# A change to a kernel

A Trainium2 kernel in Tile for eight cores. Each change is traced through the code before it is run; then its result is given, and at the end why.

## The inputs

From the reference program:

~~~python
kernel_name = 'mk_recurrent_d1_jaxref_r8_7eb575'
~~~

The reference program's inputs, by name, type and shape, before any split over the cores:

~~~text
L0_attn_x: bfloat16 [32, 256, 128]
L0_attn_W_q: bfloat16 [128, 128]
L0_attn_b_q: bfloat16 [128]
L0_attn_W_k: bfloat16 [128, 128]
L0_attn_b_k: bfloat16 [128]
L0_attn_W_v: bfloat16 [128, 128]
L0_attn_b_v: bfloat16 [128]
L0_attn_W_o: bfloat16 [128, 128]
L0_attn_b_o: bfloat16 [128]
L0_attn_rel_k_table: bfloat16 [5, 8]
L0_attn_rel_v_table: bfloat16 [5, 8]
L0_ffn_gate_w: bfloat16 [128, 8]
L0_ffn_gate_b: bfloat16 [8]
L0_ffn_w1: bfloat16 [8, 128, 512]
L0_ffn_b1: bfloat16 [8, 512]
L0_ffn_w2: bfloat16 [8, 512, 128]
L0_ffn_b2: bfloat16 [8, 128]
~~~

## The kernel

This version passes the check below.

~~~python
import math
import concourse.bass as bass
import concourse.tile as tile
from concourse import mybir
from concourse.libnrt import PhysicalAddress, get_dma_mask_from_physical, logical_to_physical_core_id
BF = mybir.dt.bfloat16
F32 = mybir.dt.float32
ALU = mybir.AluOpType
ACT = mybir.ActivationFunctionType
AX = mybir.AxisListType
B, S, E, H, D = 4, 256, 128, 16, 8
NT = 8
FF, NE = 512, 8
NEG = -30000.0
SC = 1.0 / math.sqrt(8.0)
def input_shard_spec():
    return {"L0_attn_x": (("core_a", "core_b", "hbm"), None, None)}
def kernel(tc, ins, outs):
    nc = tc.nc
    out = outs[0]
    x = ins["L0_attn_x"]
    V, A, G, T, SY = nc.vector, nc.scalar, nc.gpsimd, nc.tensor, nc.sync
    with (
        tc.sbuf_pool(name="const", bufs=1) as cp,
        tc.sbuf_pool(name="work", bufs=1) as wp,
        tc.sbuf_pool(name="rot", bufs=2) as rp,
        tc.psum_pool(name="psum", bufs=4) as pp,
    ):
        PS = lambda shape, dt=F32: pp.tile(shape, dt, name="ps")
        xt = wp.tile([128, NT, 128], BF, name="xt")
        xv = x[:, :, :].rearrange("b (n p) e -> p (b n) e", p=128)
        SY.dma_start(xt[:, 0:4, :], xv[:, 0:4, :])
        A.dma_start(xt[:, 4:8, :], xv[:, 4:8, :])
        wq = cp.tile([128, 128], BF, name="wq")
        wk = cp.tile([128, 128], BF, name="wk")
        wv = cp.tile([128, 128], BF, name="wv")
        wo = cp.tile([128, 128], BF, name="wo")
        gw = cp.tile([128, NE], BF, name="gw")
        rows = cp.tile([34, 128], BF, name="rows")
        SY.dma_start(wq[:], ins["L0_attn_W_q"][:, :])
        A.dma_start(wk[:], ins["L0_attn_W_k"][:, :])
        SY.dma_start(rows[32:33, :], ins["L0_attn_b_q"][:].unsqueeze(0))
        SY.dma_start(rows[33:34, :], ins["L0_attn_b_k"][:].unsqueeze(0))
        SY.dma_start(rows[0:32, :], ins["L0_ffn_b1"][:, :].rearrange("e (c f) -> (e c) f", f=128))
        relkT = cp.tile([8, 5], BF, name="relkT")
        A.dma_start(relkT[:], ins["L0_attn_rel_k_table"][:, :].rearrange("r d -> d r"), allow_slow_non_contiguous=True)
        SY.dma_start(wv[:], ins["L0_attn_W_v"][:, :])
        SY.dma_start(gw[:], ins["L0_ffn_gate_w"][:, :])
        relv = cp.tile([128, 5, 8], BF, name="relv")
        SY.dma_start(relv[:], ins["L0_attn_rel_v_table"][:, :].partition_broadcast(128))
        bvb = cp.tile([128, 128], BF, name="bvb")
        SY.dma_start(bvb[:], ins["L0_attn_b_v"][:].partition_broadcast(128))
        gbb = cp.tile([128, NE], BF, name="gbb")
        SY.dma_start(gbb[:], ins["L0_ffn_gate_b"][:].partition_broadcast(128))
        SY.dma_start(wo[:], ins["L0_attn_W_o"][:, :])
        bob = cp.tile([128, 128], BF, name="bob")
        SY.dma_start(bob[:], ins["L0_attn_b_o"][:].partition_broadcast(128))
        b2 = cp.tile([NE, 128], BF, name="b2")
        SY.dma_start(b2[:], ins["L0_ffn_b2"][:, :])
        ident = cp.tile([128, 128], BF, name="ident")
        G.memset(ident[:], 1.0)
        G.affine_select(ident[:], ident[:], pattern=[[1, 128]], compare_op=ALU.is_equal, fill=0.0, base=0, channel_multiplier=-1)
        half = cp.tile([128, NT], F32, name="half")
        G.memset(half[:], -0.5)
        summ = cp.tile([128, 16], BF, name="summ")
        G.memset(summ[:], 1.0)
        G.affine_select(summ[:], summ[:], pattern=[[-8, 16]], compare_op=ALU.is_ge, fill=0.0, base=0, channel_multiplier=1)
        G.affine_select(summ[:], summ[:], pattern=[[8, 16]], compare_op=ALU.is_ge, fill=0.0, base=7, channel_multiplier=-1)
        hm = cp.tile([128, 4], F32, name="hm")
        V.tensor_reduce(hm[:], summ[:].rearrange("p (r j) -> p j r", j=4), axis=AX.X, op=ALU.add)
        seld = cp.tile([8, 16, 8], BF, name="seld")
        G.memset(seld[:], 1.0)
        G.affine_select(seld[:], seld[:], pattern=[[0, 16], [-1, 8]], compare_op=ALU.is_equal, fill=0.0, base=0, channel_multiplier=1)
        ones = cp.tile([128, 128], BF, name="ones")
        V.memset(ones[:], 1.0)
        mean1 = cp.tile([128, 128], BF, name="mean1")
        V.memset(mean1[:], 1.0 / 128.0)
        CT = cp.tile([128, 2312], BF, name="CT")
        c32 = CT[0:32, :]
        EKv = lambda a: a[:, 0:512].rearrange("p (k c) -> p k c", c=128)
        TSv = lambda a: a[:, 512:644].rearrange("p (h c) -> p h c", c=33)
        TMv = lambda a: a[:, 644:776].rearrange("p (h c) -> p h c", c=33)
        BMv = lambda a: a[:, 776:1160].rearrange("p (h c) -> p h c", c=96)
        BKv = lambda a: a[:, 1160:1288]
        SDv = lambda a: a[:, 1288:1800].rearrange("p (j k) -> p j k", k=128)
        SJv = lambda a: a[:, 1800:2312].rearrange("p (j k) -> p j k", k=128)
        V.memset(c32[:, 0:512], 1.0)
        V.memset(c32[:, 512:1160], 0.0)
        V.memset(c32[:, 1160:2312], 1.0)
        G.affine_select(EKv(c32), EKv(c32), pattern=[[-32, 4], [1, 128]], compare_op=ALU.is_equal, fill=0.0, base=0, channel_multiplier=-1)
        G.affine_select(TMv(c32), TMv(c32), pattern=[[0, 4], [-1, 33]], compare_op=ALU.is_ge, fill=NEG, base=-1, channel_multiplier=1)
        G.affine_select(BMv(c32), BMv(c32), pattern=[[0, 4], [-1, 96]], compare_op=ALU.is_ge, fill=NEG, base=-1, channel_multiplier=32)
        G.affine_select(BKv(c32), BKv(c32), pattern=[[1, 128]], compare_op=ALU.is_ge, fill=0.0, base=0, channel_multiplier=-32)
        G.affine_select(BKv(c32), BKv(c32), pattern=[[-1, 128]], compare_op=ALU.is_ge, fill=0.0, base=31, channel_multiplier=32)
        G.affine_select(TSv(c32), TSv(c32), pattern=[[0, 4], [1, 33]], compare_op=ALU.is_ge, fill=NEG, base=-2, channel_multiplier=-1)
        blk = cp.tile([32, 128], BF, name="blk")
        V.memset(blk[:], 1.0)
        G.affine_select(blk[:], blk[:], pattern=[[1, 128]], compare_op=ALU.is_ge, fill=0.0, base=96, channel_multiplier=-32)
        G.affine_select(blk[:], blk[:], pattern=[[-1, 128]], compare_op=ALU.is_ge, fill=0.0, base=-65, channel_multiplier=32)
        G.affine_select(blk[:], blk[:], pattern=[[1, 128]], compare_op=ALU.is_ge, fill=0.0, base=-32, channel_multiplier=0)
        G.affine_select(SJv(c32), SJv(c32), pattern=[[-1, 4], [0, 128]], compare_op=ALU.is_equal, fill=0.0, base=0, channel_multiplier=1)
        V.tensor_tensor(SDv(c32), SJv(c32), blk[:].unsqueeze(1).to_broadcast([32, 4, 128]), ALU.add)
        for r in range(1, 4):
            SY.dma_start(CT[32 * r : 32 * r + 32, :], c32)
        EK, TS, TM, BM, BK, SD, SJ = (f(CT[:]) for f in (EKv, TSv, TMv, BMv, BKv, SDv, SJv))
        mng = wp.tile([128, NT, 4, 32], BF, name="mng")
        G.memset(mng[:], 0.0)
        G.affine_select(mng[:, :, :, 4:7], mng[:, :, :, 4:7], pattern=[[0, NT], [0, 4], [-32, 3]], compare_op=ALU.is_ge, fill=NEG, base=-32, channel_multiplier=1)
        w1 = cp.tile([128, NE, FF], BF, name="w1")
        SY.dma_start(w1[:], ins["L0_ffn_w1"][:, :, :].rearrange("e h f -> h e f"))
        w2 = cp.tile([128, NE, 4, 128], BF, name="w2")
        SY.dma_start(w2[:], ins["L0_ffn_w2"][:, :, :].rearrange("e (c p) h -> p e c h", p=128))
        st = wp.tile([128, NT, 6], F32, name="st")
        mv = wp.tile([128, NT, 2], F32, name="mv")
        for n in range(NT):
            V.bn_stats(st[:, n, :], xt[:, n, :])
            V.bn_aggr(mv[:, n, :], st[:, n, :])
        rstd = wp.tile([128, NT], F32, name="rstd")
        ve = wp.tile([128, NT], F32, name="ve")
        V.tensor_scalar(ve[:], mv[:, :, 1], 1e-5, None, ALU.add)
        G.tensor_tensor(rstd[:], ve[:], half[:], ALU.pow)
        xn = wp.tile([128, NT, 128], BF, name="xn")
        for n in range(NT):
            V.tensor_scalar(xn[:, n, :], xt[:, n, :], mv[:, n, 0:1], rstd[:, n : n + 1], ALU.subtract, ALU.mult)
        bps = PS([128, 34], BF)
        T.transpose(bps[:], rows[:], ident[0:34, 0:34])
        bT = cp.tile([128, 34], F32, name="bT")
        V.tensor_copy(bT[:], bps[:])
        bqs = cp.tile([128, 1], F32, name="bqs")
        V.tensor_scalar(bqs[:], bT[:, 32:33], SC, None, ALU.mult)
        rps = PS([128, 5])
        T.matmul(rps[:], seld[:].rearrange("a h d -> a (h d)"), relkT[:], start=True, stop=True)
        rk = cp.tile([128, 5], F32, name="rk")
        V.tensor_copy(rk[:], rps[:])
        rkd = cp.tile([128, 2], F32, name="rkd")
        V.tensor_scalar(rkd[:, 0:1], rk[:, 2:3], rk[:, 0:1], None, ALU.subtract)
        V.tensor_scalar(rkd[:, 1:2], rk[:, 1:2], rk[:, 0:1], None, ALU.subtract)
        xT = wp.tile([128, NT * 128], BF, name="xT")
        xnTp = wp.tile([128, 2 + NT * 128], BF, name="xnTp")
        V.memset(xnTp[:, 0:2], 0.0)
        xnT = xnTp[:, 2:]
        pst = PS([128, 1024], BF)
        for n in range(NT):
            T.transpose(pst[:, n * 128 : (n + 1) * 128], xt[:, n, :], ident[:])
        A.copy(xT[:], pst[:])
        pst2 = PS([128, 1024], BF)
        for n in range(NT):
            T.transpose(pst2[:, n * 128 : (n + 1) * 128], xn[:, n, :], ident[:])
        V.tensor_copy(xnT, pst2[:])
        QT = wp.tile([128, 1024], BF, name="QT")
        KT = wp.tile([128, 1024], BF, name="KT")
        Qm = wp.tile([128, 4, 1024], BF, name="Qm")
        for c in range(2):
            sl = slice(c * 512, (c + 1) * 512)
            qk = PS([128, 2, 512])
            T.matmul(qk[:, 0, :], wq[:], xnT[:, sl], start=True, stop=True)
            T.matmul(qk[:, 1, :], wk[:], xnT[:, sl], start=True, stop=True)
            A.activation(QT[:, sl], qk[:, 0, :], ACT.Identity, bias=bqs[:], scale=SC)
            A.activation(KT[:, sl], qk[:, 1, :], ACT.Identity, bias=bT[:, 33:34], scale=1.0)
            for j in range(4):
                V.tensor_scalar(Qm[:, j, sl], QT[:, sl], hm[:, j : j + 1], None, ALU.mult)
        bvr = cp.tile([128, 3, 128], BF, name="bvr")
        for i in range(3):
            G.tensor_tensor(
                bvr[:, i, :].rearrange("p (h d) -> p h d", d=8),
                bvb[:].rearrange("p (h d) -> p h d", d=8),
                relv[:, i, :].unsqueeze(1).to_broadcast([128, 16, 8]),
                ALU.add,
            )
        Vx = wp.tile([128, 3, NT, 16, 9], BF, name="Vx")
        G.memset(Vx[:, :, :, :, 8:9], 1.0)
        for i in (2, 1, 0):
            vp = PS([128, 8, 128])
            for hf in range(2):
                T.matmul(vp[:, 4 * hf : 4 * hf + 4, :], mean1[:], bvr[:, i : i + 1, :].to_broadcast([128, 4, 128]), start=True, stop=False, skip_group_check=True)
            for n in range(NT):
                o = 2 + n * 128 - (1 if i == 1 else 0)
                T.matmul(vp[:, n, :], xnTp[:, o : o + 128], wv[:], start=False, stop=True, skip_group_check=True)
            A.copy(Vx[:, i, :, :, 0:8], vp[:].rearrange("p n (h d) -> p n h d", d=8))
        prd = wp.tile([128, 2, 1024], BF, name="prd")
        V.memset(prd[:, 1, 0:1], 0.0)
        V.scalar_tensor_tensor(prd[:, 0, :], KT[:], rkd[:, 0:1], QT[:], ALU.add, ALU.mult)
        V.scalar_tensor_tensor(prd[:, 1, 1:1024], KT[:, 0:1023], rkd[:, 1:2], QT[:, 1:1024], ALU.add, ALU.mult)
        bnp = PS([128, NT, 2, 16])
        for n in range(NT):
            for i in range(2):
                T.matmul(bnp[:, n, i, :], prd[:, i, n * 128 : (n + 1) * 128], summ[:], start=True, stop=True)
        bsc = wp.tile([128, NT, 2, 16], F32, name="bsc")
        V.tensor_copy(bsc[:], bnp[:])
        for n in range(0, NT, 2):
            V.memset(bsc[0:1, n, 1, :], NEG)
        gps = PS([128, 72])
        T.matmul(gps[:, 64:72], ones[:], gw[:], start=True, stop=True)
        for n in range(NT):
            T.matmul(gps[:, n * 8 : n * 8 + 8], xT[:, n * 128 : (n + 1) * 128], gw[:], start=True, stop=True)
        gsb = wp.tile([128, 72], F32, name="gsb")
        V.tensor_copy(gsb[:], gps[:])
        lg = wp.tile([128, NT, 8], F32, name="lg")
        mx8 = wp.tile([128, NT, 8], F32, name="mx8")
        gm = wp.tile([128, NT, 8], F32, name="gm")
        V.tensor_tensor(gm[:], gsb[:, 64:72].unsqueeze(1).to_broadcast([128, NT, 8]), mv[:, :, 0:1].to_broadcast([128, NT, 8]), ALU.mult)
        V.tensor_tensor(lg[:], gsb[:, 0:64].rearrange("p (n e) -> p n e", e=8), gm[:], ALU.subtract)
        V.tensor_tensor(lg[:], lg[:], rstd[:].unsqueeze(2).to_broadcast([128, NT, 8]), ALU.mult)
        V.tensor_tensor(lg[:], lg[:], gbb[:].unsqueeze(1).to_broadcast([128, NT, 8]), ALU.add)
        for n in range(NT):
            V.max(mx8[:, n, :], lg[:, n, :])
        msk = wp.tile([128, NT, 8], F32, name="msk")
        V.tensor_tensor(msk[:], lg[:], mx8[:, :, 1:2].to_broadcast([128, NT, 8]), ALU.is_ge)
        mskb = wp.tile([128, NT, 8], BF, name="mskb")
        V.tensor_copy(mskb[:], msk[:])
        mxr = wp.tile([128, NT, 16], F32, name="mxr")
        mT = wp.tile([128, 1024], BF, name="mT")
        bs2 = wp.tile([128, NT, 2, 16], F32, name="bs2")
        be = wp.tile([128, NT, 2, 16], BF, name="be")
        zz = wp.tile([128, 2, NT, 16, 9], BF, name="zz")
        RG = lambda r: slice(32 * r, 32 * r + 32)
        MORD = [(1, 0, 0), (1, 2, 0), (1, 0, 1), (1, 2, 1), (0, 0, 0), (0, 2, 0)]
        EORD = [(1, 2, 0), (1, 0, 0), (1, 2, 1), (1, 0, 1), (0, 2, 0), (0, 0, 0)]
        def mtile(b, wide, r0, jp):
            sp = PS([128, 2, 512])
            lists = []
            for k, r in enumerate((r0, r0 + 1)):
                rs, ops = RG(r), []
                c0 = b * 256
                if wide:
                    v, nh, j0, q0, w, d0 = sp[:, k, :].rearrange("p (j c) -> p j c", c=256), 2, 2 * jp, c0 + 128, 256, 128
                else:
                    v, nh, j0, q0, w, d0 = sp[:, k, :].rearrange("p (j c) -> p j c", c=128), 4, 0, c0, 128, 0
                for jj in range(nh):
                    ops.append((v[:, jj, :], Qm[rs, j0 + jj, q0 : q0 + 128], KT[rs, c0 : c0 + w]))
                ops.append((v[:, :, d0 + 32 : d0 + 128], BK[rs, :], BM[rs, 0:nh, :]))
                for kk in range(4):
                    lo = 1 if (kk == 0 and not wide) else 0
                    ops.append((v[:, :, d0 + 32 * kk - 1 + lo : d0 + 32 * kk + 32], EK[rs, kk, :], TM[rs, 0:nh, lo:33]))
                lists.append(ops)
            def fin():
                n = 2 * b + wide
                if wide:
                    dst = mxr[:, n, :].rearrange("p (r j) -> p r j", j=4)[:, r0 : r0 + 2, 2 * jp : 2 * jp + 2]
                    V.tensor_reduce(dst, sp[:].rearrange("p r (j c) -> p r j c", c=256), axis=AX.X, op=ALU.max)
                else:
                    dst = mxr[:, n, 4 * r0 : 4 * r0 + 8]
                    V.tensor_reduce(dst, sp[:].rearrange("p r (j c) -> p (r j) c", c=128), axis=AX.X, op=ALU.max)
            return lists, fin
        def etile(b, P0, P1, wide, r0, jp):
            sp = PS([128, 2, 512])
            lists = []
            for k, r in enumerate((r0, r0 + 1)):
                rs, ops = RG(r), []
                c0 = b * 256
                if wide:
                    v = sp[:, k, :].rearrange("p (j c) -> p j c", c=256)
                    for jj in range(2):
                        j = 2 * jp + jj
                        ops.append((v[:, jj, :], KT[rs, c0 : c0 + 128], Qm[rs, j, c0 : c0 + 256]))
                    for jj in range(2):
                        j = 2 * jp + jj
                        ops.append((v[:, jj, 0:128], SD[rs, j, :], mT[rs, c0 : c0 + 128]))
                        ops.append((v[:, jj, 128:256], SJ[rs, j, :], mT[rs, c0 + 128 : c0 + 256]))
                    nh = 2
                else:
                    v = sp[:, k, :].rearrange("p (j c) -> p j c", c=128)
                    for j in range(4):
                        ops.append((v[:, j, :], KT[rs, c0 + 128 : c0 + 256], Qm[rs, j, c0 + 128 : c0 + 256]))
                    for j in range(4):
                        ops.append((v[:, j, :], SD[rs, j, :], mT[rs, c0 + 128 : c0 + 256]))
                    nh = 4
                for kk in range(4):
                    w = 32 if (kk == 3 and not wide) else 33
                    ops.append((v[:, :, 32 * kk : 32 * kk + w], EK[rs, kk, :], TS[rs, 0:nh, 0:w]))
                lists.append(ops)
            def fin():
                if wide:
                    dst = P0[:].rearrange("p (r j) c -> p r j c", j=4)[:, r0 : r0 + 2, 2 * jp : 2 * jp + 2, :]
                    A.activation(dst, sp[:].rearrange("p r (j c) -> p r j c", c=256), ACT.Exp)
                else:
                    A.activation(P1[:, 4 * r0 : 4 * r0 + 8, :], sp[:].rearrange("p r (j c) -> p (r j) c", c=128), ACT.Exp)
            return lists, fin
        def emit(tiles):
            lists = [l for t in tiles for l in t[0]]
            for i in range(max(len(l) for l in lists)):
                for l in lists:
                    if i < len(l):
                        o, lh, rh = l[i]
                        T.matmul(o, lh, rh, start=i == 0, stop=i == len(l) - 1, skip_group_check=True)
            for t in tiles:
                t[1]()
        def after_max(b):
            n0 = 2 * b
            for i in range(2):
                V.tensor_tensor(mxr[:, n0 : n0 + 2, :], mxr[:, n0 : n0 + 2, :], bsc[:, n0 : n0 + 2, i, :], ALU.max)
            v4 = lambda ap: ap.rearrange("p n (r j) -> p n r j", j=4)
            V.tensor_scalar(mng[:, n0 : n0 + 2, :, 0:4], v4(mxr[:, n0 : n0 + 2, :]), -1.0, None, ALU.mult)
            mps = PS([128, 256], BF)
            for k in range(2):
                T.transpose(mps[:, k * 128 : (k + 1) * 128], mng[:, n0 + k].rearrange("p r k -> p (r k)"), ident[:])
            V.tensor_copy(mT[:, b * 256 : (b + 1) * 256], mps[:])
            for i in range(2):
                G.tensor_tensor(v4(bs2[:, n0 : n0 + 2, i, :]), v4(bsc[:, n0 : n0 + 2, i, :]), mng[:, n0 : n0 + 2, :, 0:4], ALU.add)
            A.activation(be[:, n0 : n0 + 2], bs2[:, n0 : n0 + 2], ACT.Exp)
            for i, vi in ((0, 2), (1, 1)):
                for k in range(2):
                    G.tensor_tensor(zz[:, i, n0 + k], Vx[:, vi, n0 + k], be[:, n0 + k, i, :].unsqueeze(2).to_broadcast([128, 16, 9]), ALU.mult)
        s = wp.tile([128, NT, 128], F32, name="s")
        rden = wp.tile([128, NT, 16], F32, name="rden")
        def pv(b, P0, P1):
            op = PS([128, 2, 512])
            for qb in range(2):
                n = 2 * b + qb
                o = op[:, qb, 0:144]
                for i in range(2):
                    T.matmul(o, ident[:], zz[:, i, n].rearrange("p h d -> p (h d)"), start=i == 0, stop=False, skip_group_check=True)
                for h in range(H):
                    oh = op[:, qb, 9 * h : 9 * h + 9]
                    T.matmul(oh, P0[:, h, qb * 128 : qb * 128 + 128], Vx[:, 0, 2 * b, h, :], start=False, stop=qb == 0, skip_group_check=True)
                    if qb:
                        T.matmul(oh, P1[:, h, :], Vx[:, 0, 2 * b + 1, h, :], start=False, stop=True, skip_group_check=True)
            ov4 = op[:, :, 0:144].rearrange("p q (h d) -> p q h d", d=9)
            V.reciprocal(rden[:, 2 * b : 2 * b + 2, :], ov4[:, :, :, 8])
            O = rp.tile([128, 2, 16, 8], BF, name="O")
            V.tensor_tensor(O[:], ov4[:, :, :, 0:8], rden[:, 2 * b : 2 * b + 2, :].unsqueeze(3).to_broadcast([128, 2, 16, 8]), ALU.mult)
            otp = PS([128, 256], BF)
            for k in range(2):
                T.transpose(otp[:, k * 128 : (k + 1) * 128], O[:, k].rearrange("p h d -> p (h d)"), ident[:])
            OT = rp.tile([128, 256], BF, name="OT")
            V.tensor_copy(OT[:], otp[:])
            sp = PS([128, 2, 128])
            T.matmul(sp[:], mean1[:], bob[:].unsqueeze(1).to_broadcast([128, 2, 128]), start=True, stop=False, skip_group_check=True)
            for k in range(2):
                T.matmul(sp[:, k, :], OT[:, k * 128 : (k + 1) * 128], wo[:], start=False, stop=True, skip_group_check=True)
            A.copy(s[:, 2 * b : 2 * b + 2, :], sp[:])
        acc = wp.tile([128, NT, 128], F32, name="acc")
        def ffn():
            mkT = wp.tile([8, 1024], BF, name="mkT")
            mkp = PS([8, 1024], BF)
            for n in range(NT):
                T.transpose(mkp[:, n * 128 : (n + 1) * 128], mskb[:, n, :], ident[:])
            V.tensor_copy(mkT[:], mkp[:])
            ap_ = PS([128, 8, 128])
            for n in range(NT):
                T.matmul(ap_[:, n, :], mkT[:, n * 128 : (n + 1) * 128], b2[:], start=n % 4 == 0, stop=True, skip_group_check=True)
            A.copy(acc[:], ap_[:])
            yield
            for e in range(NE):
                h1 = rp.tile([128, 4, 1024], BF, name="h1")
                for c in range(4):
                    hp = PS([128, 2, 512])
                    for t in range(2):
                        T.matmul(hp[:, t, :], w1[:, e, c * 128 : (c + 1) * 128], xnT[:, t * 512 : (t + 1) * 512], start=True, stop=True)
                    A.activation(h1[:, c, :], hp[:].rearrange("p t c -> p (t c)"), ACT.Relu, bias=bT[:, e * 4 + c : e * 4 + c + 1])
                    if c % 2:
                        yield
                yp = PS([128, 8, 128])
                for n in range(NT):
                    for c in range(4):
                        T.matmul(yp[:, n, :], h1[:, c, n * 128 : (n + 1) * 128], w2[:, e, c, :], start=c == 0, stop=c == 3, skip_group_check=True)
                    V.scalar_tensor_tensor(acc[:, n, :], yp[:, n, :], msk[:, n, e : e + 1], acc[:, n, :], ALU.mult, ALU.add)
                yield
        fg = ffn()
        for st_ in range(B + 1):
            if st_ > 0:
                P0 = rp.tile([128, 16, 256], BF, name="P0")
                P1 = rp.tile([128, 16, 128], BF, name="P1")
            for k in range(6):
                if st_ == 0:
                    if k % 2 == 0:
                        emit([mtile(0, *MORD[k]), mtile(0, *MORD[k + 1])])
                elif st_ < B:
                    emit([mtile(st_, *MORD[k]), etile(st_ - 1, P0, P1, *EORD[k])])
                elif k % 2 == 0:
                    emit([etile(st_ - 1, P0, P1, *EORD[k]), etile(st_ - 1, P0, P1, *EORD[k + 1])])
                next(fg, None)
            if st_ < B:
                after_max(st_)
            if st_ > 0:
                pv(st_ - 1, P0, P1)
        for _ in fg:
            pass
        th = wp.tile([128, NT, 128], F32, name="th")
        res = wp.tile([128, NT, 128], BF, name="res")
        ov = out[:, :, :].rearrange("b (n p) e -> p (b n) e", p=128)
        rcv = [wp.tile([128, 7, 2, 128], BF, name=f"rcv{b}") for b in range(B)]
        cc_ = tc.collective(replica_groups=[list(range(8))], shared_outs=[r[:] for r in rcv], sems=B)
        cc = cc_.__enter__()
        for b in range(B):
            ns = slice(2 * b, 2 * b + 2)
            A.activation(th[:, ns], acc[:, ns], ACT.Tanh, scale=0.5)
            V.tensor_scalar(th[:, ns], th[:, ns], 0.5, 0.5, ALU.mult, ALU.add)
            G.tensor_tensor(s[:, ns], s[:, ns], acc[:, ns], ALU.mult)
            V.tensor_tensor(s[:, ns], s[:, ns], th[:, ns], ALU.mult)
            V.tensor_tensor(res[:, ns], s[:, ns], xt[:, ns], ALU.add)
            SY.dma_start(ov[:, ns, :], res[:, ns, :])
            for arm in tc.SwitchCoreId([mybir.EngineType.Pool, mybir.EngineType.SP]):
                me = arm.logical % 8
                base = arm.logical - me
                if me:
                    dst = logical_to_physical_core_id(base, arm.node_id_4, trn_type="TRN2")
                    pa = PhysicalAddress.from_phys(dst, node_id=arm.node_id_4)
                    full = get_dma_mask_from_physical(arm.pa.phys, dst)
                    eng = [k for k in range(16) if full >> k & 1][:8]
                    cc.remote_dma(rcv[b][:, me - 1], res[:, ns], remote_sem=cc.sems[b], pid=pa.pnc, routing_id=pa.rid, dma_engine_mask=sum(1 << k for k in eng))
                else:
                    if b == 0:
                        cc.wait_entry_barrier(synchronizes=[r[:] for r in rcv])
                    cc.wait_inc(cc.sems[b], 56, acquire=[rcv[b][:]])
                    for k in range(2):
                        SY.dma_start(ov[:, 8:64, :].rearrange("p (r n) e -> p r n e", n=8)[:, :, 2 * b + k, :], rcv[b][:, :, k, :])
        cc_.__exit__(None, None, None)
~~~

## The check

Each version is built for the chip and then run in the instruction-level simulator with its race detector on. The run must end, and the outputs must be finite and agree with the reference within bounds. A version can fail by a data race, a semaphore race, a deadlock, NaN or inf, wrong values, a read of memory that it has not written, or a refusal by the build. The simulator fills memory that was never written with NaN and refuses most reads of bytes that still belong to an earlier tile. Tile gives a tile its slot at its first write; tiles of one tag take their slots in the order in which the code first writes them, while other ready work may be reordered; a deadlock over slots is found when the kernel is built.

## Change 1, to the kernel above

~~~diff
--- before.py
+++ after.py
@@ -60,14 +60,10 @@
         ident = cp.tile([128, 128], BF, name="ident")
         G.memset(ident[:], 1.0)
         G.affine_select(ident[:], ident[:], pattern=[[1, 128]], compare_op=ALU.is_equal, fill=0.0, base=0, channel_multiplier=-1)
-        half = cp.tile([128, NT], F32, name="half")
-        G.memset(half[:], -0.5)
         summ = cp.tile([128, 16], BF, name="summ")
         G.memset(summ[:], 1.0)
         G.affine_select(summ[:], summ[:], pattern=[[-8, 16]], compare_op=ALU.is_ge, fill=0.0, base=0, channel_multiplier=1)
         G.affine_select(summ[:], summ[:], pattern=[[8, 16]], compare_op=ALU.is_ge, fill=0.0, base=7, channel_multiplier=-1)
-        hm = cp.tile([128, 4], F32, name="hm")
-        V.tensor_reduce(hm[:], summ[:].rearrange("p (r j) -> p j r", j=4), axis=AX.X, op=ALU.add)
         seld = cp.tile([8, 16, 8], BF, name="seld")
         G.memset(seld[:], 1.0)
         G.affine_select(seld[:], seld[:], pattern=[[0, 16], [-1, 8]], compare_op=ALU.is_equal, fill=0.0, base=0, channel_multiplier=1)
@@ -75,53 +71,58 @@
         V.memset(ones[:], 1.0)
         mean1 = cp.tile([128, 128], BF, name="mean1")
         V.memset(mean1[:], 1.0 / 128.0)
-        CT = cp.tile([128, 2312], BF, name="CT")
-        c32 = CT[0:32, :]
-        EKv = lambda a: a[:, 0:512].rearrange("p (k c) -> p k c", c=128)
-        TSv = lambda a: a[:, 512:644].rearrange("p (h c) -> p h c", c=33)
-        TMv = lambda a: a[:, 644:776].rearrange("p (h c) -> p h c", c=33)
-        BMv = lambda a: a[:, 776:1160].rearrange("p (h c) -> p h c", c=96)
-        BKv = lambda a: a[:, 1160:1288]
-        SDv = lambda a: a[:, 1288:1800].rearrange("p (j k) -> p j k", k=128)
-        SJv = lambda a: a[:, 1800:2312].rearrange("p (j k) -> p j k", k=128)
-        V.memset(c32[:, 0:512], 1.0)
-        V.memset(c32[:, 512:1160], 0.0)
-        V.memset(c32[:, 1160:2312], 1.0)
-        G.affine_select(EKv(c32), EKv(c32), pattern=[[-32, 4], [1, 128]], compare_op=ALU.is_equal, fill=0.0, base=0, channel_multiplier=-1)
-        G.affine_select(TMv(c32), TMv(c32), pattern=[[0, 4], [-1, 33]], compare_op=ALU.is_ge, fill=NEG, base=-1, channel_multiplier=1)
-        G.affine_select(BMv(c32), BMv(c32), pattern=[[0, 4], [-1, 96]], compare_op=ALU.is_ge, fill=NEG, base=-1, channel_multiplier=32)
-        G.affine_select(BKv(c32), BKv(c32), pattern=[[1, 128]], compare_op=ALU.is_ge, fill=0.0, base=0, channel_multiplier=-32)
-        G.affine_select(BKv(c32), BKv(c32), pattern=[[-1, 128]], compare_op=ALU.is_ge, fill=0.0, base=31, channel_multiplier=32)
-        G.affine_select(TSv(c32), TSv(c32), pattern=[[0, 4], [1, 33]], compare_op=ALU.is_ge, fill=NEG, base=-2, channel_multiplier=-1)
+        CA = cp.tile([128, 1156], BF, name="CA")
+        CB = cp.tile([128, 1156], BF, name="CB")
+        cview = lambda a: (
+            a[:, 0:512].rearrange("p (k c) -> p k c", c=128),
+            a[:, 512:640],
+            a[:, 640:772].rearrange("p (h c) -> p h c", c=33),
+            a[:, 772:1156].rearrange("p (h c) -> p h c", c=96),
+        )
+        dview = lambda a: (
+            a[:, 0:512].rearrange("p (j k) -> p j k", k=128),
+            a[:, 512:1024].rearrange("p (j k) -> p j k", k=128),
+            a[:, 1024:1156].rearrange("p (h c) -> p h c", c=33),
+        )
+        ek, bk, tm, bm = cview(CA[0:32, :])
+        sd, sj, ts = dview(CB[0:32, :])
+        V.memset(CA[0:32, 0:640], 1.0)
+        V.memset(CA[0:32, 640:1156], 0.0)
+        G.affine_select(ek, ek, pattern=[[-32, 4], [1, 128]], compare_op=ALU.is_equal, fill=0.0, base=0, channel_multiplier=-1)
+        G.affine_select(tm, tm, pattern=[[0, 4], [-1, 33]], compare_op=ALU.is_ge, fill=NEG, base=-1, channel_multiplier=1)
+        G.affine_select(bm, bm, pattern=[[0, 4], [-1, 96]], compare_op=ALU.is_ge, fill=NEG, base=-1, channel_multiplier=32)
+        G.affine_select(bk, bk, pattern=[[1, 128]], compare_op=ALU.is_ge, fill=0.0, base=0, channel_multiplier=-32)
+        G.affine_select(bk, bk, pattern=[[-1, 128]], compare_op=ALU.is_ge, fill=0.0, base=31, channel_multiplier=32)
+        for r in range(1, 4):
+            SY.dma_start(CA[32 * r : 32 * r + 32, :], CA[0:32, :])
+        st = wp.tile([128, NT, 6], F32, name="st")
+        mv = wp.tile([128, NT, 2], F32, name="mv")
+        for n in range(NT):
+            V.bn_stats(st[:, n, :], xt[:, n, :])
+        for n in range(NT):
+            V.bn_aggr(mv[:, n, :], st[:, n, :])
+        rstd = wp.tile([128, NT], F32, name="rstd")
+        nmr = wp.tile([128, NT], F32, name="nmr")
+        G.tensor_scalar(rstd[:], mv[:, :, 1], 1e-5, -0.5, ALU.add, ALU.pow)
         blk = cp.tile([32, 128], BF, name="blk")
-        V.memset(blk[:], 1.0)
+        G.memset(blk[:], 1.0)
         G.affine_select(blk[:], blk[:], pattern=[[1, 128]], compare_op=ALU.is_ge, fill=0.0, base=96, channel_multiplier=-32)
         G.affine_select(blk[:], blk[:], pattern=[[-1, 128]], compare_op=ALU.is_ge, fill=0.0, base=-65, channel_multiplier=32)
         G.affine_select(blk[:], blk[:], pattern=[[1, 128]], compare_op=ALU.is_ge, fill=0.0, base=-32, channel_multiplier=0)
-        G.affine_select(SJv(c32), SJv(c32), pattern=[[-1, 4], [0, 128]], compare_op=ALU.is_equal, fill=0.0, base=0, channel_multiplier=1)
-        V.tensor_tensor(SDv(c32), SJv(c32), blk[:].unsqueeze(1).to_broadcast([32, 4, 128]), ALU.add)
+        G.memset(sj, 1.0)
+        G.affine_select(sj, sj, pattern=[[-1, 4], [0, 128]], compare_op=ALU.is_equal, fill=0.0, base=0, channel_multiplier=1)
+        G.memset(ts, 0.0)
+        G.affine_select(ts, ts, pattern=[[0, 4], [1, 33]], compare_op=ALU.is_ge, fill=NEG, base=-2, channel_multiplier=-1)
+        G.tensor_tensor(sd, sj, blk[:].unsqueeze(1).to_broadcast([32, 4, 128]), ALU.add)
         for r in range(1, 4):
-            SY.dma_start(CT[32 * r : 32 * r + 32, :], c32)
-        EK, TS, TM, BM, BK, SD, SJ = (f(CT[:]) for f in (EKv, TSv, TMv, BMv, BKv, SDv, SJv))
+            SY.dma_start(CB[32 * r : 32 * r + 32, :], CB[0:32, :])
+        EK, BK, TM, BM = cview(CA[:])
+        SD, SJ, TS = dview(CB[:])
         mng = wp.tile([128, NT, 4, 32], BF, name="mng")
         G.memset(mng[:], 0.0)
         G.affine_select(mng[:, :, :, 4:7], mng[:, :, :, 4:7], pattern=[[0, NT], [0, 4], [-32, 3]], compare_op=ALU.is_ge, fill=NEG, base=-32, channel_multiplier=1)
-        w1 = cp.tile([128, NE, FF], BF, name="w1")
-        SY.dma_start(w1[:], ins["L0_ffn_w1"][:, :, :].rearrange("e h f -> h e f"))
-        w2 = cp.tile([128, NE, 4, 128], BF, name="w2")
-        SY.dma_start(w2[:], ins["L0_ffn_w2"][:, :, :].rearrange("e (c p) h -> p e c h", p=128))
-        st = wp.tile([128, NT, 6], F32, name="st")
-        mv = wp.tile([128, NT, 2], F32, name="mv")
-        for n in range(NT):
-            V.bn_stats(st[:, n, :], xt[:, n, :])
-            V.bn_aggr(mv[:, n, :], st[:, n, :])
-        rstd = wp.tile([128, NT], F32, name="rstd")
-        ve = wp.tile([128, NT], F32, name="ve")
-        V.tensor_scalar(ve[:], mv[:, :, 1], 1e-5, None, ALU.add)
-        G.tensor_tensor(rstd[:], ve[:], half[:], ALU.pow)
-        xn = wp.tile([128, NT, 128], BF, name="xn")
-        for n in range(NT):
-            V.tensor_scalar(xn[:, n, :], xt[:, n, :], mv[:, n, 0:1], rstd[:, n : n + 1], ALU.subtract, ALU.mult)
+        hm = cp.tile([128, 4], F32, name="hm")
+        V.tensor_reduce(hm[:], summ[:].rearrange("p (r j) -> p j r", j=4), axis=AX.X, op=ALU.add)
         bps = PS([128, 34], BF)
         T.transpose(bps[:], rows[:], ident[0:34, 0:34])
         bT = cp.tile([128, 34], F32, name="bT")
@@ -143,10 +144,18 @@
         for n in range(NT):
             T.transpose(pst[:, n * 128 : (n + 1) * 128], xt[:, n, :], ident[:])
         A.copy(xT[:], pst[:])
-        pst2 = PS([128, 1024], BF)
-        for n in range(NT):
-            T.transpose(pst2[:, n * 128 : (n + 1) * 128], xn[:, n, :], ident[:])
-        V.tensor_copy(xnT, pst2[:])
+        xn = wp.tile([128, NT, 128], BF, name="xn")
+        V.scalar_tensor_tensor(nmr[:], mv[:, :, 0], -1.0, rstd[:], ALU.mult, ALU.mult)
+        for n in range(NT):
+            if n % 4 < 2:
+                V.tensor_scalar(xn[:, n, :], xt[:, n, :], mv[:, n, 0:1], rstd[:, n : n + 1], ALU.subtract, ALU.mult)
+            else:
+                A.activation(xn[:, n, :], xt[:, n, :], ACT.Identity, bias=nmr[:, n : n + 1], scale=rstd[:, n : n + 1])
+        for c in range(2):
+            pst2 = PS([128, 512], BF)
+            for n in range(4):
+                T.transpose(pst2[:, n * 128 : (n + 1) * 128], xn[:, 4 * c + n, :], ident[:])
+            V.tensor_copy(xnT[:, c * 512 : (c + 1) * 512], pst2[:])
         QT = wp.tile([128, 1024], BF, name="QT")
         KT = wp.tile([128, 1024], BF, name="KT")
         Qm = wp.tile([128, 4, 1024], BF, name="Qm")
@@ -159,6 +168,8 @@
             A.activation(KT[:, sl], qk[:, 1, :], ACT.Identity, bias=bT[:, 33:34], scale=1.0)
             for j in range(4):
                 V.tensor_scalar(Qm[:, j, sl], QT[:, sl], hm[:, j : j + 1], None, ALU.mult)
+        prd = wp.tile([128, 2, 1024], BF, name="prd")
+        bsc = wp.tile([128, NT, 2, 16], F32, name="bsc")
         bvr = cp.tile([128, 3, 128], BF, name="bvr")
         for i in range(3):
             G.tensor_tensor(
@@ -169,26 +180,26 @@
             )
         Vx = wp.tile([128, 3, NT, 16, 9], BF, name="Vx")
         G.memset(Vx[:, :, :, :, 8:9], 1.0)
-        for i in (2, 1, 0):
-            vp = PS([128, 8, 128])
-            for hf in range(2):
-                T.matmul(vp[:, 4 * hf : 4 * hf + 4, :], mean1[:], bvr[:, i : i + 1, :].to_broadcast([128, 4, 128]), start=True, stop=False, skip_group_check=True)
+        def values():
+            for i in (2, 1, 0):
+                vp = PS([128, 8, 128])
+                for hf in range(2):
+                    T.matmul(vp[:, 4 * hf : 4 * hf + 4, :], mean1[:], bvr[:, i : i + 1, :].to_broadcast([128, 4, 128]), start=True, stop=False, skip_group_check=True)
+                for n in range(NT):
+                    o = 2 + n * 128 - (1 if i == 1 else 0)
+                    T.matmul(vp[:, n, :], xnTp[:, o : o + 128], wv[:], start=False, stop=True, skip_group_check=True)
+                A.copy(Vx[:, i, :, :, 0:8], vp[:].rearrange("p n (h d) -> p n h d", d=8))
+        def bands():
+            V.memset(prd[:, 1, 0:1], 0.0)
+            V.scalar_tensor_tensor(prd[:, 0, :], KT[:], rkd[:, 0:1], QT[:], ALU.add, ALU.mult)
+            V.scalar_tensor_tensor(prd[:, 1, 1:1024], KT[:, 0:1023], rkd[:, 1:2], QT[:, 1:1024], ALU.add, ALU.mult)
+            bnp = PS([128, NT, 2, 16])
             for n in range(NT):
-                o = 2 + n * 128 - (1 if i == 1 else 0)
-                T.matmul(vp[:, n, :], xnTp[:, o : o + 128], wv[:], start=False, stop=True, skip_group_check=True)
-            A.copy(Vx[:, i, :, :, 0:8], vp[:].rearrange("p n (h d) -> p n h d", d=8))
-        prd = wp.tile([128, 2, 1024], BF, name="prd")
-        V.memset(prd[:, 1, 0:1], 0.0)
-        V.scalar_tensor_tensor(prd[:, 0, :], KT[:], rkd[:, 0:1], QT[:], ALU.add, ALU.mult)
-        V.scalar_tensor_tensor(prd[:, 1, 1:1024], KT[:, 0:1023], rkd[:, 1:2], QT[:, 1:1024], ALU.add, ALU.mult)
-        bnp = PS([128, NT, 2, 16])
-        for n in range(NT):
-            for i in range(2):
-                T.matmul(bnp[:, n, i, :], prd[:, i, n * 128 : (n + 1) * 128], summ[:], start=True, stop=True)
-        bsc = wp.tile([128, NT, 2, 16], F32, name="bsc")
-        V.tensor_copy(bsc[:], bnp[:])
-        for n in range(0, NT, 2):
-            V.memset(bsc[0:1, n, 1, :], NEG)
+                for i in range(2):
+                    T.matmul(bnp[:, n, i, :], prd[:, i, n * 128 : (n + 1) * 128], summ[:], start=True, stop=True)
+            V.tensor_copy(bsc[:], bnp[:])
+            for n in range(0, NT, 2):
+                V.memset(bsc[0:1, n, 1, :], NEG)
         gps = PS([128, 72])
         T.matmul(gps[:, 64:72], ones[:], gw[:], start=True, stop=True)
         for n in range(NT):
@@ -208,6 +219,10 @@
         V.tensor_tensor(msk[:], lg[:], mx8[:, :, 1:2].to_broadcast([128, NT, 8]), ALU.is_ge)
         mskb = wp.tile([128, NT, 8], BF, name="mskb")
         V.tensor_copy(mskb[:], msk[:])
+        w1 = cp.tile([128, NE, FF], BF, name="w1")
+        SY.dma_start(w1[:], ins["L0_ffn_w1"][:, :, :].rearrange("e h f -> h e f"))
+        w2 = cp.tile([128, NE, 4, 128], BF, name="w2")
+        SY.dma_start(w2[:], ins["L0_ffn_w2"][:, :, :].rearrange("e (c p) h -> p e c h", p=128))
         mxr = wp.tile([128, NT, 16], F32, name="mxr")
         mT = wp.tile([128, 1024], BF, name="mT")
         bs2 = wp.tile([128, NT, 2, 16], F32, name="bs2")
@@ -363,6 +378,10 @@
                 P1 = rp.tile([128, 16, 128], BF, name="P1")
             for k in range(6):
                 if st_ == 0:
+                    if k == 2:
+                        bands()
+                    if k == 4:
+                        values()
                     if k % 2 == 0:
                         emit([mtile(0, *MORD[k]), mtile(0, *MORD[k + 1])])
                 elif st_ < B:
~~~

### Trace

**Step 1, inventory in diff order.**
- H1: `half` and its memset go; `hm` moves further down.
- H2: `CT` [128, 2312] becomes `CA` and `CB`, [128, 1156] each, with views from `cview`/`dview`. Two replication loops replace one. Statistics move up, `rstd` becomes one GpSimd `tensor_scalar`, `nmr` replaces `ve`, and the `blk`, `sj`, `ts` and `sd` fills move to GpSimd. The `w1`/`w2` loads leave this place, and `hm` lands here.
- H3: `xn` is split between VectorE and ScalarE; `pst2` becomes two [128, 512] BF tiles of tag "ps".
- H4: `prd` and `bsc` are declared earlier, without writes.
- H5: the value and band code becomes `values()` and `bands()`.
- H6: the `w1`/`w2` loads follow `mskb`.
- H7: `bands()` is called at `st_ == 0, k == 2`, and `values()` at `k == 4`.

**Step 2, column ranges of CA.** `ek` is 0:512, `bk` 512:640, `tm` 640:772 (4·33 = 132) and `bm` 772:1156 (4·96 = 384). `V.memset(CA[0:32, 0:640], 1.0)` covers `ek` and `bk` exactly; `V.memset(CA[0:32, 640:1156], 0.0)` covers `tm` and `bm`. The old fills were 1.0 for EK and BK, 0.0 for TM and BM, and the five `affine_select` patterns, bases and multipliers are unchanged. The tuple order of `cview` is ek, bk, tm, bm, which matches `EK, BK, TM, BM = cview(CA[:])`. No view is crossed.

**Step 3, column ranges of CB.** `sd` is 0:512, `sj` 512:1024 and `ts` 1024:1156. Are all bytes written before the copy of row block 0? `G.memset(sj, 1.0)`, `G.memset(ts, 0.0)` and `G.tensor_tensor(sd, ...)` write 512 + 132 + 512 = 1156 columns. All are written on partitions 0–31, and `CB[32 * r : 32 * r + 32, :]` fills the other three blocks for r = 1, 2, 3. The unpack `SD, SJ, TS = dview(CB[:])` follows the return order. The copies read tracked tiles, so Tile waits for their producers.

**Step 4, GpSimd neighbours.** `sd` reads `sj` and `blk`, both written by earlier Pool instructions. The Trainium skill's GPSIMD page warns that Pool instructions are no barrier between Q7 cores when a core reads partitions another core wrote. Here every operand starts at partition 0 and each element reads its own partition, so cores 0 and 1 read only what they wrote. Tile also adds the waits it needs. The broadcast `blk[:].unsqueeze(1).to_broadcast([32, 4, 128])` is 32×4×128, the shape of `sj`. All operands are in SBUF.

**Step 5, is the new rstd right?** `G.tensor_scalar(rstd[:], mv[:, :, 1], 1e-5, -0.5, ALU.add, ALU.pow)` gives (var + 1e-5)^-0.5 over [128, 8], the value that `ve` with `half` gave. The input is fp32 in SBUF with a step of 2 elements (8 bytes), and the output is fp32 SBUF. The two operations are chained immediates. The old code already ran `ALU.pow` on this engine, though as a two-tensor instruction; whether the one-tensor form has a separate builder rule is not printed. No remaining line names `half` or `ve`.

**Step 6, statistics order.** All eight `bn_stats` precede all eight `bn_aggr`; aggregate n reads `st[:, n, :]`, written in the first loop for n = 0, 3 and 7 alike. `rstd` follows the last aggregate, and a tracked dependency covers VectorE to GpSimd.

**Step 7, the split of xn.** `nmr` is mean·(-1)·rstd, [128, 8]. For n = 0, 1, 4, 5 VectorE computes (x − mean)·rstd. For n = 2, 3, 6, 7 ScalarE computes Identity(rstd·x + nmr), the same quantity up to fp32 rounding before BF. Is a tensor scale legal? The skill's ScalarE page says scale and bias may each be an immediate or a [128,1] per-partition pointer; `rstd[:, n : n + 1]` and `nmr[:, n : n + 1]` are that shape. Gating reads `xT`, `gsb` and `mv`, so the rounding of `xn` cannot flip the top-two choice.

**Step 8, pst2 halves.** c = 0 transposes xn 0..3 into columns 0:512 and writes `xnTp` 2:514; c = 1 takes xn 4..7 and writes 514:1026. Each tile is 1024 bytes per partition, inside one bank. The `i == 1` value read at n = 4 takes `xnTp` 513:641, across both halves; both copies precede it in code. At n = 0 it takes 1:129, whose first column is zeroed by `V.memset(xnTp[:, 0:2], 0.0)`.

**Step 9, first reads against deferred writes.** Who reads `bsc`, `Vx` and `prd` first? `prd` is used only in `bands()`. `bsc` and `Vx` are first read in `after_max(0)`, called after the k loop of `st_ == 0`; `bands()` at k = 2 and `values()` at k = 4 come earlier. The ones column of `Vx` is written by `G.memset(Vx[:, :, :, :, 8:9], 1.0)`, still in the straight code. `hm` precedes `Qm`. `w1` is first read by `ffn` at k = 1, after its DMA in the straight code.

**Step 10, can tag "ps" deadlock?** The largest tile is 4 KiB, two banks; four slots use all eight banks. The order is bps, rps, pst, pst2 twice, qk twice, gps, two mtiles, mkp, ap_, two hp, bnp, two mtiles, and so on to three vp and two mtiles. Take bnp: it is held only by its sixteen matmuls and `V.tensor_copy(bsc[:], bnp[:])`. Its inputs `KT`, `QT`, `rkd` and `summ` need no later slot. A vp is released by one `A.copy`, with inputs `bvr`, `xnTp` and `wv`, all earlier. No `emit` is open when either function runs, so at most two live mtiles are needed at once. No cycle forms.

**Step 11, accumulation.** In vp, `hf` 0 and 1 each start one 2 KiB bank (4·128·4 bytes), then eight matmuls add. The groups stay unbroken because other live tiles own other banks.

**Step 12, SBUF and DMA.** CA + CB hold 4624 bytes per partition, as CT did; `half` and `ve` leave and `nmr` enters, so there is no growth. The SY queue may hold `w1` behind the `CB` copies, but for their data those wait only on GpSimd work that needs early tiles and the `xt` loads, so nothing circles back.

**Step 13, weighing.** No fault was found. The riskiest new access is the deferred `Vx`/`bsc` writing, closed by `if k == 2: bands()` and `if k == 4: values()` before `after_max(st_)`. The remaining doubt is the Pool `tensor_scalar` with `ALU.pow`. The forecast is a pass.

Verdict before the run: it passes the check (chance of passing: 88 in 100).

### Result

The version was refused by the build.

~~~text
AssertionError: tensor_scalar on nc.gpsimd: op0=add and op1=pow must each be one of bypass, add, subtract, mult, max, min, is_equal, is_gt, is_ge, is_le, is_lt, the Pool engine's TENSOR_SCALAR op set (neuron-cc: NCC_IXCG966 "Instruction engine check failed (Pool)"; a bit-vector op pair is a Vector-engine-only form there, NCC_IBIR766). not_equal and the bit-vector ops run on nc.vector.tensor_scalar; divide, pow, mod and abs_max on neither engine's tensor_scalar
~~~

## Trying a fix

Steps 5 and 13 left open whether the one-tensor pow form is legal; the message settles it. The `G.tensor_scalar(rstd[:], mv[:, :, 1], 1e-5, -0.5, ALU.add, ALU.pow)` that change 1 added has op0=add, which the Pool set holds, and op1=pow, which neither engine's tensor_scalar takes. The repair needs the two-tensor pow with `half`, and the sum in `ve`.

~~~diff
--- before.py
+++ after.py
@@ -104,5 +104,9 @@
         rstd = wp.tile([128, NT], F32, name="rstd")
         nmr = wp.tile([128, NT], F32, name="nmr")
-        G.tensor_scalar(rstd[:], mv[:, :, 1], 1e-5, -0.5, ALU.add, ALU.pow)
+        half = cp.tile([128, NT], F32, name="half")
+        G.memset(half[:], -0.5)
+        ve = wp.tile([128, NT], F32, name="ve")
+        V.tensor_scalar(ve[:], mv[:, :, 1], 1e-5, None, ALU.add)
+        G.tensor_tensor(rstd[:], ve[:], half[:], ALU.pow)
         blk = cp.tile([32, 128], BF, name="blk")
         G.memset(blk[:], 1.0)
~~~

The add runs alone on VectorE and the power as the GpSimd `tensor_tensor` that the passing kernel already used, so op1=pow is gone from every printed `tensor_scalar`. `half` and `ve` bring back 32 bytes per partition each, and only `nmr` is added beside them. The other GpSimd instruction new in kind, the `sd` add, is a plain two-tensor add in SBUF. What remains is a fault in the rest of the change that the build refusal hid. Chance of passing: 88 in 100.

The patched version passed the check.

The build now accepts the program and the check passes. The patch was not run on a chip. It cures the fault for the check, giving up only the fusion of add and power, so two instructions and the tiles `half` and `ve` return. No other printed line needs it. The forecast calls the `sd` add "new in kind", but the starting kernel already ran a GpSimd two-tensor add, for `bvr`.

## Why change 1 failed

An operation is legal per instruction form as well as per engine, a rule that the build's message supplies. Before change 1 the power ran on the same engine as `G.tensor_tensor`, with its exponent in `half`, and the addition stood alone on VectorE, so no `tensor_scalar` carried a power. Moving the fused line to VectorE would not have helped.

On a chip. The build refuses this version, so no program exists and nothing reaches a chip.

The trace in hindsight. Step 5 reached the deciding line and quoted it, but weighed it wrongly. It checked the arithmetic, the dtype and the stride, then leaned on "The old code already ran `ALU.pow` on this engine". It noted that this was a two-tensor instruction and called the builder rule not printed, yet step 13 kept the suspicion as a remaining doubt and forecast a pass at 88.

The printed code held a warning. The starting kernel kept a whole tile `half` filled with -0.5 and a separate `ve` only to feed a two-tensor power, a detour that a legal fused form would make pointless. No line of it used pow in a `tensor_scalar`. The exact operation list appears only in the message, but the new pairing of instruction and operation was visible. The patched version returns to that detour and passes with the rest of the change in place.

To carry over. When a change moves an operation into another instruction form, alone or fused with a second operation, check that the new form accepts each of its operations on its engine. That the engine accepts the operation in another form, as it accepts `pow` in `tensor_tensor` here, does not show it.
